# A change to a kernel

A Trainium2 kernel in raw Bass. Each change is traced through the code before it is run; then its result is given, and at the end why.

## The inputs

From the reference program:

~~~python
kernel_name = 'mk_gps_d2_gnn_r8_9a125d'
~~~

The reference program's inputs, by name, type and shape:

~~~text
x: float32 [384, 1024]
src: int32 [6144]
dst: int32 [6144]
edge_type_5: int32 [6144]
L0_gnn_edge_type_weights: float32 [4]
L0_gnn_wq: float32 [1024, 1024]
L0_gnn_bq: float32 [1024]
L0_gnn_wk: float32 [1024, 1024]
L0_gnn_bk: float32 [1024]
L0_gnn_wv: float32 [1024, 1024]
L0_gnn_bv: float32 [1024]
L0_gnn_wiq: float32 [1024, 1024]
L0_gnn_biq: float32 [1024]
L0_gnn_wik: float32 [1024, 1024]
L0_gnn_bik: float32 [1024]
L0_gnn_wiv: float32 [1024, 1024]
L0_gnn_biv: float32 [1024]
L0_gnn_wo: float32 [1024, 1024]
L0_gnn_bo: float32 [1024]
L0_mix_Wq: float32 [1024, 512]
L0_mix_Wk: float32 [1024, 512]
L0_mix_Wv: float32 [1024, 512]
L0_mix_Wo: float32 [512, 1024]
L0_mix_bo: float32 [1024]
L0_ffn_w1: float32 [512, 1024]
L0_ffn_b1: float32 [512]
L0_ffn_w2: float32 [1024, 512]
L0_ffn_b2: float32 [1024]
L1_gnn_W1: float32 [1024, 512]
L1_gnn_b1: float32 [512]
L1_gnn_Wg: float32 [4, 1024, 1]
L1_gnn_bg: float32 [4, 1]
L1_mix_Wq: float32 [1024, 1024]
L1_mix_bq: float32 [1024]
L1_mix_Wk: float32 [1024, 1024]
L1_mix_bk: float32 [1024]
L1_mix_Wv: float32 [1024, 1024]
L1_mix_bv: float32 [1024]
L1_mix_Wp: float32 [1024, 1024]
L1_mix_bp: float32 [1024]
L1_ffn_gate_W: float32 [1024, 8]
L1_ffn_W1: float32 [8, 1024, 256]
L1_ffn_b1: float32 [8, 256]
L1_ffn_W2: float32 [8, 256, 1024]
L1_ffn_b2: float32 [8, 1024]
~~~

## The kernel

This version passes the check below. Parts that the changes do not touch are left out, as marked.

~~~python
import concourse.bass as bass
from concourse import mybir
import math
from contextlib import ExitStack
F32 = mybir.dt.float32
F32R = mybir.dt.float32r
BF16 = mybir.dt.bfloat16
F16 = mybir.dt.float16
I32 = mybir.dt.int32
U32 = mybir.dt.uint32
ALU = mybir.AluOpType
ACT = mybir.ActivationFunctionType
X = mybir.AxisListType.X
P = 128
N = 384
NT = N // P
D = 1024
KD = D // P
# ... lines 19 to 21 left out
E = 6144
EC = E // P
NTYPE = 4
HOPS = 4
EXPERTS, EHID = 8, 256
HALF = 512
EPS = 1e-5
# ... lines 29 to 37 stand in the diff
ROWS = {}
_at = 0
for _n, _l in (("biv", D), ("bo", D), ("mix_bo", D), ("ffn_b1", HID), ("ffn_b2", D), ("gnn_b1", HID),
# ... lines 41 to 50 left out
COLS = {"v1": 0, "q1": 8, "k1": 16, "q2": 24, "k2": 32, "e1": 40}
def schedule():
    steps, units = [], []
    def unit(name, i):
        steps.append(("unit", len(units), name, i))
        units.append((name, i))
    def run(name, a, b):
# ... lines 58 to 81 stand in the diff
    run("q1", 0, 2)
    steps.append(("mix0_kT", (0, 1)))
    run("q1", 2, 3)
    steps.append(("mix0_kT", (2,)))
    run("q1", 3, 4)
    steps.append(("mix0_context",))
    run("q1", 4, 6)
    steps.append(("mix0_qT", (0, 1)))
    run("q1", 6, 7)
    steps.append(("mix0_qT", (2, 3)))
    run("q1", 7, 8)
# ... lines 93 to 99 stand in the diff
    steps.append(("scores", 0))
    steps.append(("scores", 1))
    steps.append(("exps", 0))
# ... lines 103 to 155 left out
    after = {1: [("hop_dot", 0)], 3: [("hop_row", 0), ("hop_mul", 0)], 4: [("hop_msg", 0), *exps("q", 0, 0)],
             5: [*exps("q", 0, 1), *ends("q", 0, 0)], 6: [("hop_sum", 0), *exps("q", 0, 2), *ends("q", 0, 1), ("hop_dot", 1)],
             7: ends("q", 0, 2), 8: [("hop_row", 1), *exps("k", 0, 0), ("hop_mul", 1)],
             9: [("hop_msg", 1), *exps("k", 0, 1), *ends("k", 0, 0)],
             10: [("queries", 0), *exps("k", 0, 2), *ends("k", 0, 1)],
             11: [("hop_sum", 1), ("queries", 1), *ends("k", 0, 2)], 12: [("hop_dot", 2)],
# ... lines 162 to 211 left out
    steps = list(steps)
# ... lines 213 to 232 left out
def plan_banks():
    uses, fulls, where = [0] * 8, [0] * 8, {}
    def product(name, bank, unit=None):
        uses[bank] += 1
        if unit is None:
            fulls[bank] += 1
            where[name] = (bank, uses[bank], None, fulls[bank])
        else:
            where[name] = (bank, uses[bank], "unit", unit + 1)
    single = group = 0
    for s in STEPS:
        kind = s[0]
        if kind == "unit":
# ... lines 246 to 252 stand in the diff
                    product(f"{name}.{i}", i % 6 if name == "e1" else single % 6, u)
                    single += 1
            else:
                per = NODE_MAJOR[name][1]
                if i % per == 0:
                    for t in range(NT):
                        b = {("wo", 0): (0, 6, 1), ("e2", 0): (4, 5, 0), ("e2", 8): (1, 2, 3)}.get((name, i), tuple(range(
# ... lines 260 to 273 stand in the diff
            for k in range(KD):
                product(f"{s[1]}.{k}", (0, 6, 1, 2, 3, 4, 5, 7)[k] if s[1] == "xn1" else k)
        elif kind == "transpose_y":
            for k in range(2 * s[1], 2 * s[1] + 2):
                product(f"y.{k}", 6 + k % 2)
        elif kind == "degree":
            product("degree", 7)
        elif kind == "norm":
            product("norm", 7)
        elif kind == "mix0_kT":
            for t in s[1]:
                product(f"kn.{t}", 6 + t % 2)
        elif kind == "mix0_context":
            product("mix_context", 7)
# ... lines 288 to 342 left out
def gps_kernel(nc, weights, x_in, edges, rows, cols, tiny, w1_in, w2_in, gate_in, eb2_in, out):
    with ExitStack() as ctx:
        def sem(name):
            return ctx.enter_context(nc.semaphore(name))
        base = (nc.sbuf_base + 63) // 64 * 64
        fence = ctx.enter_context(nc.sbuf_tensor("fence", [P, (nc.sbuf_usable_end - nc.sbuf_base) // 4 - 16], F32))
        del fence
        def at(name, shape, dt, kib):
            return nc.alloc_sbuf_tensor_at(name, shape, dt, offset=base + int(kib * 1024))
        XA, R0, R1, R2, R3, AT, MASK, CNT, RAWS, HIS, LOS, ROWS_AT, SMALL = (
# ... lines 353 to 358 left out
        mask = at("mask", [P, NT, N], F32, MASK)
        count = at("count", [P, NT, N], F32, CNT)
        def pair(name, chunks, width, kib):
            return at(name, [P, 2, chunks, width], F32R, kib)
        TT = {"xn1": pair("xn1T", KD, N, R0), "v1": pair("v1T", KD, N, R1), "q1": pair("q1T", KD, N, R1),
              "k1": pair("k1T", KD, N, R3), "o": pair("oT", KD, N, R0), "mixo": pair("mixoT", KH, N, XA),
# ... lines 365 to 390 stand in the diff
        qcat = at("qcat", [P, 2, 2, N], F32R, AT)
        kcat = at("kcat", [P, 2, 2, N], F32R, AT + 6)
        prob = at("prob", [P, 2, NT, N], F32, AT + 12)
# ... lines 394 to 399 left out
        mkn = at("mkn", [P, 2, NT, HID], F32R, R3)
        mvn = at("mvn", [P, 2, NT, HID], F32R, R3 + 12)
# ... lines 402 to 449 left out
        ones = at("ones", [P, P], F32, SMALL + 0.75)
# ... lines 451 to 453 left out
        w8 = at("w8", [P, 3, 4], F32, SMALL + 1.625)
        stats = at("stats", [P, NT, 2, 6], F32, SMALL + 1.6875)
        mv = at("mv", [P, NT, 2], F32, SMALL + 1.875)
# ... lines 457 to 463 left out
        top1 = at("top1", [P, 2, NT], F32, SMALL + 2.125)
        rsum = at("rsum", [P, 2, NT], F32, SMALL + 2.1875)
        nmax = at("nmax", [P, 2, NT], F32, SMALL + 2.25)
        mk_s = at("mk_s", [P, 3, KH], F32, SMALL + 2.3125)
        h8 = at("h8", [P, NT, 8], F32, SMALL + 2.375)
        q_s = at("q_s", [P, 8, NT], F32, SMALL + 2.5)
        w_s = at("w_s", [P, 2, 2], F32, SMALL + 2.625)
        aij = at("aij", [P, 2, NT], F32, SMALL + 2.6875)
        den = at("den", [P, 6], F32, SMALL + 2.75)
        k8 = at("k8", [P, NT, 8], F32, SMALL + 2.8125)
        span = at("span", [P, 2, 2, NT], F32, SMALL + 2.9375)
# ... lines 475 to 482 stand in the diff
        raw_landed = [sem(f"raw_landed{r}") for r in range(RAW)]
        hi_split = sem("hi_split")
# ... lines 485 to 489 left out
        bo_added, b2_landed, x1_added, bp_added = (sem(n) for n in ("bo_added", "b2_landed", "x1_added", "bp_added"))
        x_tile = [sem(f"x_tile{t}") for t in range(NT)]
# ... lines 492 to 503 stand in the diff
        v_ones = sem("v_ones")
        node_split = sem("node_split")
# ... lines 506 to 534 left out
        def out_of(name):
            return bank[WHERE[name][0]]
        def wait_bank(pe, name):
            b, n, _, _ = WHERE[name]
            if n > 1:
                pe.wait_ge(bank_emptied[b], n - 1)
        def wait_full(eng, name):
            b, _, by, n = WHERE[name]
            eng.wait_ge(unit_done if by else bank_full[b], n)
        def full(ins, name):
            ins.then_inc(bank_full[WHERE[name][0]], 1)
        def wait_emptied(eng, name):
            b, n, _, _ = WHERE[name]
            eng.wait_ge(bank_emptied[b], n)
        def emptied(ins, name):
            ins.then_inc(bank_emptied[WHERE[name][0]], 1)
# ... lines 551 to 574 left out
        def _(sp):
            sp.dma_start(edge_i[:], edges).then_inc(edges_landed, 16)
# ... lines 577 to 587 left out
            for s in STEPS:
                if s[0] == "unit":
# ... lines 590 to 602 left out
                    if (name, i) == ("g1", 1):
                        load_row("wg0", lambda: wait_emptied(sp, "v2.1.2"))
# ... lines 605 to 638 left out
        def _(pool):
            pn = [0]
            def link(ins):
                pn[0] += 1
                ins.then_inc(p_chain, 1)
                pool.wait_ge(p_chain, pn[0])
            link(pool.memset(minus_round[:], -ROUND))
            pool.memset(minus_half[:], -0.5).then_inc(consts, 1)
            link(pool.memset(ident[:], 0.0))
            link(pool.affine_select(out=ident[:], in_=ident[:], compare_op=ALU.not_equal, fill=1.0, base=0,
                                    pattern=[[-1, P]], channel_multiplier=1))
# ... lines 650 to 664 stand in the diff
            def norm_power():
                for t in range(NT):
                    pool.wait_ge(ln_stats, NT * lns[0] + t + 1)
                    ins = pool.tensor_tensor(rstd[:, t:t + 1], var[:, t:t + 1], minus_half[:, 0:1], ALU.pow)
                    if lns[0] in (0, 2) and t < NT - 1:
                        link(ins)
                        ins = pool.tensor_scalar(shift[:, 1, t:t + 1], mv[:, t, 0:1], rstd[:, t:t + 1], -1.0, ALU.mult, ALU.mult)
                    ins.then_inc(ln_rstd, 1)
                lns[0] += 1
# ... lines 674 to 701 stand in the diff
                if s[0] == "in_stats":
                    t = s[1]
                    pool.wait_ge(in_var, t + 1)
                    link(pool.tensor_scalar(power_in[:, t:t + 1], mv[:, t, 1:2], 1.0 + EPS, EPS * EPS, ALU.mult, ALU.add))
# ... lines 706 to 712 left out
                if s[0] == "x_out":
# ... lines 714 to 716 left out
                    pool.tensor_scalar(shift[:, 1, t:t + 1], mv[:, t, 0:1], rstd[:, t:t + 1], -1.0, ALU.mult,
# ... lines 718 to 724 left out
                        own, other = slice(64 * r, 64 * r + 64), slice(64 - 64 * r, 128 - 64 * r)
                        pool.dma_start(f(kcat[other, r]), f(kcat[own, r])).then_inc(k_twice, 16)
# ... lines 727 to 736 stand in the diff
                        add_row("bo", t, base1).then_inc(bo_added, 16)
                    pool.wait_ge(bo_added, 16 * NT)
# ... lines 739 to 760 left out
                if s[0] == "gate":
# ... lines 762 to 764 left out
                    pool.tensor_copy(expert[:], expert_i[:]).then_inc(consts, 1)
# ... lines 766 to 768 left out
        def _(act):
# ... lines 770 to 797 left out
            def soft_exp(name, c, t):
# ... lines 799 to 804 left out
                for j in range(nh):
                    hs = slice(j * DH, (j + 1) * DH)
                    act.activation(dst[:, hs], src[:, hs], ACT.Exp, bias=h8[:, t, j:j + 1],
                                   accum_out=k8[:, t, j:j + 1]).then_inc(q_exp, 1)
            for t in range(NT - 1):
                act.wait_ge(ln_rstd, t + 1)
                act.activation(xn1[:, t], x_sb[:, t], ACT.Identity, bias=shift[:, 1, t:t + 1],
                               scale=rstd[:, t:t + 1]).then_inc(xn1_ready, 1)
            split_up_to(0)
            for s in EVAC_STEPS:
                kind = s[0]
# ... lines 816 to 822 stand in the diff
                    if s[1] == "xn4":
                        for t in range(NT - 1):
# ... lines 825 to 829 left out
                    for k in range(KD):
                        chunk_hi(s[1], k, f"{s[1]}.{k}")
                    if s[1] == "xn1":
# ... lines 833 to 838 left out
                if kind == "unit":
# ... lines 840 to 842 left out
                    if name in ("v1", "q1", "k1"):
                        if (name, i) == ("q1", 0):
                            wait_unit(act, "v2", 7)
# ... lines 846 to 857 left out
                    if name == "mk":
                        act.wait_ge(mk_max, i + 1)
                        emptied(act.activation(ekT[:, i], out_of(f"mk.{i}")[:, 0:N], ACT.Exp, bias=mk_s[:, 0, i:i + 1],
                                               accum_out=mk_s[:, 1, i:i + 1]), f"mk.{i}")
                    if name in NODE_MAJOR and i % NODE_MAJOR[name][1] == NODE_MAJOR[name][1] - 1:
                        c = i // NODE_MAJOR[name][1]
                        for t in range(NT):
                            pr = f"{name}.{c}.{t}"
                            sl = slice(c * HALF, (c + 1) * HALF)
                            if name == "v2":
                                wait_emptied(act, pr)
                                hi_part(v2[:, 0, t, sl], v2f[:, t, sl])
                            if name == "v":
# ... lines 871 to 877 stand in the diff
                if kind in ("ahead", "ahead_hi"):
                    split_up_to(split[0])
# ... lines 880 to 907 left out
                if kind == "exps":
                    h = s[1]
                    act.wait_ge(s_max, h + 1)
                    for t in range(NT):
                        act.activation(prob[:, h % 2, t], prob[:, h % 2, t], ACT.Exp, scale=0.125,
                                       bias=nmax[:, h % 2, t:t + 1], accum_out=rsum[:, h % 2, t:t + 1]).then_inc(s_exp, 1)
# ... lines 914 to 921 left out
                if kind == "attend":
                    h = s[1]
                    hs = slice(64 * (h % 2), 64 * (h % 2) + 64)
                    if h == 0:
                        wait_unit(act, "k1", 7)
                    hi_part(TT["o"][hs, 0, h // 2], out_of(f"attend.{h}")[hs, 0:N], f"attend.{h}")
                if kind == "ffn_abs":
# ... lines 929 to 931 left out
                    act.activation(dst[:].rearrange("p a b -> p (a b)"), src[:], ACT.Abs,
                                   accum_out=w_s[:, 0, w:w + 1]).then_inc(w_abs, 1)
                if kind == "w_cast":
# ... lines 935 to 937 left out
                    act.wait_ge(consts, 7)
                    act.activation(dst[:].rearrange("p a b -> p (a b)"), src[:], ACT.Identity,
                                   bias=minus_round[:]).then_inc(w_quant, 1)
                if kind == "gelu_table":
                    act.wait_ge(consts, 7)
# ... lines 943 to 958 left out
                if kind == "square":
# ... lines 960 to 963 left out
                    act.activation(junk[:, 0:HID], hn[:, t], ACT.Square, accum_out=h_s[:, 0, t:t + 1]).then_inc(sq_ready, 1)
# ... lines 965 to 988 left out
                if kind == "hop_row":
# ... lines 990 to 992 left out
                    for t in range(NT):
                        ins = act.activation(msg[:, t], out_of(f"ai.{n}")[:, 0:N], ACT.Tanh, bias=aij[:, 1, t:t + 1])
# ... lines 995 to 1030 left out
        def _(dve):
            vn, hi, split, late = [0], [0], [0], []
            def link(ins):
                vn[0] += 1
                ins.then_inc(v_chain, 1)
                dve.wait_ge(v_chain, vn[0])
            def note(ins):
                vn[0] += 1
                ins.then_inc(v_chain, 1)
            def noted():
                dve.wait_ge(v_chain, vn[0])
            def lo_part(dst, src, hi_ap, name=None, col=None):
                hi[0] += 1
                dve.wait_ge(act_hi, hi[0])
                if col is None:
                    ins = dve.tensor_tensor(dst, src, f(hi_ap), ALU.subtract)
                else:
                    ins = dve.scalar_tensor_tensor(dst, src, bias[:, col:col + 1], f(hi_ap), ALU.add, ALU.subtract)
# ... lines 1049 to 1051 left out
            def split_unit(u):
                dve.wait_ge(hi_split, u + 1)
                dve.tensor_tensor(w_lo[:, u % RING], raw[:, u % RAW], f(w_hi[:, u % RING]),
                                  ALU.subtract).then_inc(unit_split, 1)
# ... lines 1056 to 1065 left out
            def tile_stats(t):
# ... lines 1067 to 1069 left out
                dve.tensor_scalar(var[:, t:t + 1], mv[:, t, 1:2], EPS, None, ALU.add).then_inc(ln_stats, 1)
# ... lines 1071 to 1092 left out
            def soft_end(name, c, t):
# ... lines 1094 to 1097 left out
                ins = dve.reciprocal(k8[:, t], k8[:, t])
# ... lines 1099 to 1112 left out
            def wo_out(c, t):
                pr = f"wo.{c}.{t}"
                sl = slice(c * HALF, (c + 1) * HALF)
                dve.wait_ge(base1_ready, 16 * NT)
                wait_full(dve, pr)
                emptied(dve.tensor_tensor_reduce(out=base1[:, t, sl], in0=out_of(pr)[:], in1=base1[:, t, sl],
                                                 scale=1.0, scalar=-3.0e38, op0=ALU.add, op1=ALU.max,
                                                 accum_out=span[:, 0, c, t:t + 1]), pr)
# ... lines 1121 to 1124 left out
            def expert_split(i):
                e = i // 2
                tile = TT["h_a"] if i < KD else TT["h_b"]
# ... lines 1128 to 1134 left out
                dve.tensor_tensor(tile[:, 1, i % KD], hf[:, i % 2], f(tile[:, 0, i % KD]), ALU.subtract).then_inc(h_scaled, 1)
            def dead_edges(q, first=0, end=4):
                pr = f"keys.{q}"
# ... lines 1138 to 1173 stand in the diff
                for c in range(2):
# ... lines 1175 to 1185 stand in the diff
                    if s[1] == 0:
# ... lines 1187 to 1197 stand in the diff
                        link(dve.tensor_tensor(w8[:, 2], w8[:, 2], w8[:, 0], ALU.add))
                        dve.tensor_scalar(w8[:, 2], w8[:, 2], 8.0, None, ALU.mult).then_inc(w8_ready, 1)
                        dve.wait_ge(w8_ready, 1)
                        link(dve.tensor_scalar(value[:], cls[:], 0.0, w8[:, 2, 0:1], ALU.is_equal, ALU.mult))
                        for k in range(1, NTYPE):
                            link(dve.tensor_scalar(chosen[:], cls[:], float(k), w8[:, 2, k:k + 1], ALU.is_equal, ALU.mult))
                            ins = dve.tensor_tensor(value[:], value[:], chosen[:], ALU.add)
                            if k == NTYPE - 1:
                                ins.then_inc(valued, 1)
                            else:
                                link(ins)
                if kind == "transpose":
                    for k in range(KD):
                        chunk_lo(s[1], k, f"{s[1]}.{k}")
                        if s[1] == "xn1" and k == 0:
                            split_up_to(0)
                    split_up_to(AHEAD - 1 if s[1] == "xn1" else late.pop())
# ... lines 1215 to 1232 stand in the diff
                if kind == "norm":
                    wait_full(dve, "norm")
                    for t in range(NT):
                        ins = dve.scalar_tensor_tensor(count[:, t], count[:, t], dis[:, 1, t:t + 1], out_of("norm")[:, 0:N],
                                                       ALU.mult, ALU.mult)
                        if t == NT - 1:
                            emptied(ins, "norm")
                if kind == "unit":
# ... lines 1241 to 1248 left out
                    if name in ("q2", "k2"):
                        for r in range(2):
# ... lines 1251 to 1253 left out
                            src, high, low = ((qcat[own, i % 2, r], qcat[other, i % 2, r]) if name == "q2" else
                                              (kcat[own, r, 0], kcat[own, r, 1])), None, None
                            high, low = src
                            ins = dve.scalar_tensor_tensor(low, out_of(f"{name}.{i}")[own, 0:N],
# ... lines 1258 to 1261 left out
                            elif name == "k2":
                                ins.then_inc(k_half, 1)
                    if (name, i) == ("q", 0):
                        wait_emptied(dve, f"ffn_o.{NT - 1}.1")
                        dve.memset(f(ctx1[:]), 0.0).then_inc(ctx_f, 1)
                        dve.tensor_copy(v_hi[:, :, :, P:P + 2].rearrange("p t j c -> p (t j) c"),
                                        ones[:, 0:2 * NT * KH].rearrange("p (j c) -> p j c", c=2)).then_inc(v_ones, 1)
                    if name == "mk":
                        wait_full(dve, f"mk.{i}")
                        dve.tensor_reduce(mk_s[:, 0, i:i + 1], out_of(f"mk.{i}")[:, 0:N], X, ALU.max,
                                          negate=True).then_inc(mk_max, 1)
                    if name in NODE_MAJOR and i % NODE_MAJOR[name][1] == NODE_MAJOR[name][1] - 1:
                        c = i // NODE_MAJOR[name][1]
                        sl = slice(c * HALF, (c + 1) * HALF)
                        if name in ("v2", "v"):
# ... lines 1277 to 1281 left out
                                emptied(dve.tensor_tensor(v2f[:, t, sl] if name == "v2" else vf[:, t], out_of(pr)[:],
                                                          row(rw, c * HALF, (c + 1) * HALF), ALU.add), pr)
                            for t in range(NT):
                                wait_emptied(dve, f"{name}.{c}.{t}")
                                if name == "v2":
                                    low, high, src = v2[:, 1, t, sl], v2[:, 0, t, sl], v2f[:, t, sl]
                                else:
                                    low, high, src = v_lo[:, t], v_hi[:, t, :, 0:P], vf[:, t].rearrange("p (j c) -> p j c", c=P)
                                lo_part(low, src, high).then_inc(node_split, 1)
# ... lines 1291 to 1323 left out
                if kind == "mix0_context":
                    wait_emptied(dve, "mk.3")
# ... lines 1326 to 1349 left out
                if kind == "scores":
                    h = s[1]
                    b = h % 2
                    if h == 0:
                        dve.wait_ge(mask_ready, 16)
# ... lines 1355 to 1386 left out
                if kind == "ffn_mean":
# ... lines 1388 to 1395 left out
                    dve.tensor_scalar(raw_w[:], raw_w[:], -1.0, ROUND, ALU.max, ALU.add).then_inc(w_unit, 1)
                if kind == "in_stats":
# ... lines 1398 to 1400 left out
                    dve.bn_aggr(mv[:, t], stats[:, t]).then_inc(in_var, 1)
# ... lines 1402 to 1415 left out
                if kind == "in_round":
                    t = s[1]
                    dve.wait_ge(in_nat, t + 1)
                    dve.tensor_scalar(xq[:, t], xn2[:, t], ROUND, ROUND, ALU.add, ALU.subtract).then_inc(in_quant, 1)
# ... lines 1420 to 1437 left out
                if kind == "h_round":
                    t = s[1]
                    dve.wait_ge(sq_ready, t + 1)
                    dve.tensor_scalar(hn[:, t], hn[:, t], h_s[:, 5, t:t + 1], ROUND, ALU.mult, ALU.add).then_inc(h_rounded, 1)
# ... lines 1442 to 1470 left out
                if kind == "hop_dot":
# ... lines 1472 to 1475 left out
                    for t in range(NT):
                        for j in range(2):
                            dve.wait_ge(v_chain, vn[0] - (t + j > 0))
                            note(dve.tensor_tensor_reduce(out=gjunk[:, j], in0=g[:, t], in1=row(f"wg{n}", j * HID, (j + 1) * HID),
                                                          scale=1.0, scalar=0.0, op0=ALU.mult, op1=ALU.add,
                                                          accum_out=aij[:, j, t:t + 1]))
                    noted()
                    dve.tensor_scalar(aij[:, 1], aij[:, 1], tiny_sb[:, 4 + n:5 + n], None, ALU.add).then_inc(aij_ready, 1)
                if kind == "hop_mul":
                    wait_emptied(dve, f"ai.{s[1]}")
                    dve.tensor_tensor(msg[:], msg[:], count[:], ALU.mult).then_inc(msg_f, 1)
# ... lines 1487 to 1502 left out
                if kind == "context":
                    dve.wait_ge(ctx_f, 1)
                    for b in range(2):
# ... lines 1506 to 1510 left out
                        for r in range(2):
                            hs = slice(64 * r, 64 * r + 64)
                            note(dve.tensor_tensor(ctx1[hs, 1, js, hs], src[hs, :, hs], f(ctx1[hs, 0, js, hs]), ALU.subtract))
                            ins = dve.tensor_tensor(ctx1[hs, 1, js, P + r], src[hs, :, P], f(ctx1[hs, 0, js, P + r]),
# ... lines 1515 to 1539 left out
                if kind == "gate_weights":
                    dve.wait_ge(gate_hi, 1)
                    dve.tensor_tensor(gate2[:, :, EXPERTS:2 * EXPERTS], gate[:].rearrange("p (k e) -> p k e", e=EXPERTS),
                                      f(gate2[:, :, 0:EXPERTS]), ALU.subtract).then_inc(gate_ready, 1)
# ... lines 1544 to 1548 left out
                if kind == "gate_pick":
                    link(dve.memset(cw[:], 0.0))
                    dve.wait_ge(consts, 8)
# ... lines 1552 to 1573 left out
                if kind == "gate_rows":
                    low = slice(64, 96)
# ... lines 1576 to 1579 left out
                if kind == "eb2":
                    dve.wait_ge(eb2_hi, 1)
                    low = slice(32, 64)
                    dve.tensor_tensor(eb2_parts[low], eb2[low], f(eb2_parts[low]), ALU.subtract).then_inc(eb2_ready, 1)
        @block.tensor
        def _(pe):
# ... lines 1586 to 1596 left out
            def transposes(name, srcs):
# ... lines 1598 to 1600 left out
                full(last, name)
            def spread(name, col):
                wait_bank(pe, name)
                for t in range(NT):
# ... lines 1605 to 1611 stand in the diff
                pr = f"keys.{q}"
                wait_bank(pe, pr)
                for j in range(4):
                    c = 4 * q + j
                    for h in range(2):
                        last = pe.matmul(out_of(pr)[:, j * P:(j + 1) * P], key_part[:, h, c:c + 1].to_broadcast([P, P]),
                                         ident_h[:], start=(h == 0), stop=(h == 1))
# ... lines 1619 to 1644 stand in the diff
                        keys(0)
                    for t, k in [(t, k) for t in range(NT) for k in range(KD - 1)] + [(t, KD - 1) for t in range(NT)]:
                        if k == 0 and t < NT - 1:
                            pe.wait_ge(xn1_ready if s[1] == "xn1" else xn4_ready, t + 1)
                        elif k == 0:
                            pe.wait_ge(nat_ready, n + t + 1)
# ... lines 1651 to 1654 left out
                        if t == NT - 1:
                            full(last, pr)
                if kind == "transpose_y":
                    pe.wait_ge(y_ready, (NT + 1) * (s[1] // 2 + 1))
# ... lines 1659 to 1665 stand in the diff
                            last = pe.matmul(out_of("degree")[:, 2 * c:2 * c + 2], count[:, r, c * P:(c + 1) * P], ones[:, 0:2],
                                             start=(r == 0), stop=(r == NT - 1))
                    full(last, "degree")
                if kind == "norm":
                    pe.wait_ge(dis_ready, 1)
                    spread("norm", lambda t: dis[:, 1, t:t + 1])
# ... lines 1672 to 1770 left out
                if kind == "mix0_kT":
                    wait_emptied(pe, "mk.3")
                    for t in s[1]:
                        transposes(f"kn.{t}", [ekT[:, j, t * P:(t + 1) * P] for j in range(KH)])
                if kind == "mix0_context":
# ... lines 1776 to 1778 left out
                    wait_emptied(pe, "mv.0.2")
# ... lines 1780 to 2034 left out
~~~

## The check

Each version is built for the chip and then run in the instruction-level simulator with its race detector on. The run must end, and the outputs must be finite and agree with the reference within bounds. A version can fail by a data race, a semaphore race, a deadlock, NaN or inf, wrong values, a read of memory that it has not written, or a refusal by the build. The simulator fills memory that was never written with NaN and refuses most reads of bytes that still belong to an earlier tile. The race detector takes semaphore waits and drains, with what follows from them, as order. Queue order serves between TensorE's matmuls and transposes, except in the row-tile case below; on another engine it does not order a compute instruction's write after an earlier compute instruction's read, whatever the distance. It also counts as data races, when nothing orders them, two engines on one PSUM bank and 32-partition quadrant, reads included; two matmuls from different row tiles of one tiling mode into one bank and quadrant; and two Pool instructions in which different Q7 cores both read or both write the same 16 partitions, the cores being counted from each operand's start partition. A wait on an engine's compute instruction covers its earlier compute instructions. Most reads of SBUF or PSUM bytes last written under another tensor's name are refused, padding included.

## Change 1, to the kernel above

~~~diff
--- before.py
+++ after.py
@@ -29,9 +29,8 @@
 CLIP = 1e-5
 ROUND = 12582912.0
 NO_EDGE = -1.0e30
-FOLD, DIGIT = N // 2, 4096.0
+LATER = 4096.0
 GROUPS = EC // 4
-EARLY = 4
 LATE, BEHIND = 5, 9
 RAW, RING, AHEAD = 3, 4, 3
 TILED = RING
@@ -58,24 +57,13 @@
         for i in range(a, b):
             unit(name, i)
     steps.append(("transpose", "xn1"))
-    for i in range(GROUPS):
-        run("v1", i, i + 1) if i < KD else run("mk", i - KD, i - KD + 1)
-        if i:
-            steps.append(("graph", i - 1))
-        if i < GROUPS - 1:
-            steps.append(("edges", i))
-        if i == GROUPS - 2:
-            steps.append(("edges", GROUPS - 1))
-    steps.append(("graph", GROUPS - 1))
-    steps.append(("counts",))
-    run("v2", 0, 4)
-    for k in range(NTYPE):
-        run("v2", 4 + k, 5 + k)
-    run("mv", 0, 1)
-    steps.append(("degree",))
-    run("mv", 1, 3)
-    steps.append(("norm",))
-    run("mv", 3, 4)
+    q = 0
+    for n in range(KD + 4 + 8):
+        run("v1", n, n + 1) if n < KD else run("mk", n - KD, n - KD + 1) if n < KD + 4 else run("v2", n - KD - 4, n - KD - 3)
+        if q < GROUPS and n == 3 * q // 2:
+            steps.append(("edges", q))
+            q += 1
+    run("mv", 0, 4)
     run("mq", 0, 4)
     steps.extend([("soft_exp", "mq", 0, 0), ("ahead",), ("soft_exp", "mq", 0, 1), ("soft_end", "mq", 0, 0),
                   ("soft_exp", "mq", 0, 2), ("soft_end", "mq", 0, 1), ("soft_end", "mq", 0, 2)])
@@ -93,7 +81,11 @@
     steps.append(("mix0_out", (0, 1)))
     run("k1", 0, 1)
     steps.append(("mix0_out", (2, 3)))
-    run("k1", 1, 8)
+    run("k1", 1, 6)
+    steps.append(("degree",))
+    run("k1", 6, 7)
+    steps.append(("norm",))
+    run("k1", 7, 8)
     unit("k2", 0)
     unit("q2", 0)
     steps.append(("first_k", "q2", 1))
@@ -246,7 +238,7 @@
             _, u, name, i = s
             if name in FEATURE_MAJOR:
                 if name in ("v1", "mk"):
-                    product(f"{name}.{i}", (0, 6, 1, 2)[i % 4], u)
+                    product(f"{name}.{i}", i % 3, u)
                 elif name in ("q2", "k2"):
                     product(f"{name}.{i}", {("k2", 0): 1, ("k2", 1): 1, ("q2", 0): 4, ("q2", 2): 1}.get((name, i), 0), u)
                 else:
@@ -260,14 +252,9 @@
                             3 * (group % 2), 3 * (group % 2) + 3)))[t]
                         product(f"{name}.{i // per}.{t}", b, UNIT_OF[(name, i + per - 1)] if t == NT - 1 else None)
                     group += 1
-        elif kind == "graph":
-            if s[1] + 1 < GROUPS - 1:
-                product(f"keys.{s[1] + 1}", 7)
-            if s[1] == GROUPS - 3:
-                product(f"keys.{GROUPS - 1}", 7)
-            if s[1] == GROUPS - 1:
-                for t in range(NT):
-                    product(f"count.{t}", 3 + t)
+        elif kind == "edges":
+            if s[1] + 1 < GROUPS:
+                product(f"keys.{s[1] + 1}", 7 - (s[1] + 1) % 2)
         elif kind == "transpose":
             if s[1] == "xn1":
                 product("keys.0", 7)
@@ -365,26 +352,18 @@
               "xn3": pair("xn3T", KD, N, R0), "q1T": pair("qT_l1", KH, N, R3 + 12), "y": at("yT", [P, KD, 2, N], F32R, R1).rearrange("p k a n -> p a k n"),
               "xn4": pair("xn4T", KD, N, R0), "h_a": pair("hT_a", KD, N, R1), "h_b": pair("hT_b", KD, N, R3)}
         xn1 = at("xn1_nat", [P, NT, D], F32, R2 + 10)
-        onehot = at("onehot", [P, 8, 3, N], BF16, R3 + 2)
         edge_i = at("edge_i", [P, 3, EC], I32, R2)
         edge_f = at("edge_f", [P, 3, EC], F32, R2 + 1)
-        key = at("key", [P, EC], F32, R2 + 2)
+        key = at("key", [P, EC], F32, R3)
         four0 = at("four0", [P, EC], F32, R2 + 2.25)
         cls = at("cls", [P, EC], F32, R2 + 2.5)
-        dead = at("dead", [P, EC], F32, R2 + 3)
-        flat = at("flat", [P, EC], F32, R2 + 2.75)
-        spare = at("spare", [P, EC], F32, R2 + 3.25)
-        beyond = at("beyond", [P, 1], F32, R2 + 3.5)
-        beyond_i = at("beyond_i", [P, 1], I32, R2 + 3.53125)
+        flat = at("flat", [P, EC], F32, R3 + 0.25)
+        spare = at("spare", [P, EC], F32, R3 + 0.5)
+        beyond = at("beyond", [P, 4], F32, R3 + 0.75)
+        beyond_i = at("beyond_i", [P, 4], I32, R3 + 0.78125)
+        same = at("same", [P, 2, 4 * P], F32, R3 + 2)
+        later = at("later", [P, 7 * P], F32, R3 + 6)
         chosen = at("chosen", [P, EC], F32, R2 + 8)
-        upper = at("upper", [P, EC], F32, R2 + 3.75)
-        folded = at("folded", [P, EC], F32, R2 + 9.625)
-        digit = at("digit", [P, EC], F32, R2 + 9.8125)
-        packed = at("packed", [P, 2, N], F32, R3 + 20.5)
-        same = at("same", [P, 2, P], F32, R2 + 4)
-        later = at("later", [P, P], F32, R2 + 5)
-        node_i = at("node_i", [P, N], I32, R2 + 5.5)
-        node = at("node", [P, N], F16, R2 + 7)
         key_part = at("key_part", [P, 2, EC], F16, R2 + 9.25)
         v2f = at("v2f", [P, NT, D], F32, AT + 18)
         v2 = at("v2", [P, 2, NT, D], F32R, R2)
@@ -475,8 +454,12 @@
         power_in = at("power_in", [P, NT], F32, SMALL + 3)
         place = at("place", [P, EC + NT], I32, SMALL + 3.75)
         value = at("value", [P, EC], F32, SMALL + 4)
-        table = nc.dram_tensor("edge_table", (N * N + P, 1), F32, kind="Internal").ap()
-        table_tiles = table[0:N * N].rearrange("(t p m) o -> p t (m o)", p=P, m=N)
+        total = at("total", [P, EC], F32, SMALL + 4.25)
+        def table(name):
+            return nc.dram_tensor(name, (N * N + 4 * P, 1), F32, kind="Internal").ap()
+        def tiles_of(tab):
+            return tab[0:N * N].rearrange("(t p m) o -> p t (m o)", p=P, m=N)
+        mask_table, count_table = table("mask_table"), table("count_table")
         bank = [ctx.enter_context(nc.psum_tensor(f"bank{b}", [P, 512], F32)) for b in range(8)]
         bank_full = [sem(f"bank_full{b}") for b in range(8)]
         bank_emptied = [sem(f"bank_emptied{b}") for b in range(8)]
@@ -492,12 +475,11 @@
         small_landed = sem("small_landed")
         edges_landed = sem("edges_landed")
         consts = sem("consts")
-        onehots = sem("onehots")
-        onehots_used = sem("onehots_used")
         key_ready = sem("key_ready")
         w8_exp, w8_ln, w8_neg, w8_one, w8_ready = (sem(n) for n in ("w8_exp", "w8_ln", "w8_neg", "w8_one", "w8_ready"))
         mask_ready = sem("mask_ready")
-        table_clear, placed, valued, scattered = (sem(n) for n in ("table_clear", "placed", "valued", "scattered"))
+        mask_clear, count_clear, placed, valued = (sem(n) for n in ("mask_clear", "count_clear", "placed", "valued"))
+        scattered, summed = sem("scattered"), sem("summed")
         ln_stats, ln_rstd, nat_ready = sem("ln_stats"), sem("ln_rstd"), sem("nat_ready")
         xn1_ready, xn4_ready = sem("xn1_ready"), sem("xn4_ready")
         counted, dis_ready = sem("counted"), sem("dis_ready")
@@ -650,15 +632,6 @@
             pool.tensor_copy(ident_b[:], ident[:]).then_inc(consts, 1)
             link(pool.memset(ones[:], 1.0))
             pool.tensor_copy(ident_h[:], ident[:]).then_inc(consts, 1)
-            pool.affine_select(out=later[:], in_=ones[:], compare_op=ALU.is_gt, fill=0.0, base=0,
-                               pattern=[[1, P]], channel_multiplier=-1).then_inc(consts, 1)
-            link(pool.iota(node_i[:], pattern=[[1, N]], base=0, channel_multiplier=0))
-            pool.tensor_copy(node[:], node_i[:]).then_inc(consts, 1)
-            link(pool.iota(beyond_i[:], pattern=[[1, 1]], base=N * N, channel_multiplier=1))
-            pool.tensor_copy(beyond[:], beyond_i[:]).then_inc(consts, 1)
-            for t in range(NT):
-                ins = pool.iota(place[:, EC + t:EC + t + 1], pattern=[[1, 1]], base=t * P * (N + 1), channel_multiplier=N + 1)
-            ins.then_inc(consts, 1)
             def power(dst, src, scale, n):
                 link(pool.tensor_scalar(dst, src, scale, EPS, ALU.mult, ALU.add))
                 return pool.tensor_tensor(dst, dst, minus_half[:, 0:n], ALU.pow)
@@ -674,28 +647,46 @@
             def add_row(name, t, dst):
                 o, n = ROWS[name]
                 return pool.dma_start(dst[:, t], rows[o:o + n].partition_broadcast(P), accum_op=ALU.add)
-            def scatter(n, src):
-                pool.indirect_dma_start(table[:, :], bass.IndirectOffsetOnAxis(ap=place[:, n:n + 1].bitcast(U32), axis=0),
-                                        src, None).then_inc(scattered, 16)
-            def scatter_group(q):
-                pool.wait_ge(placed, q + 1)
-                for c in range(4 * q, 4 * q + 4):
-                    pool.wait_ge(scattered, 16 * (NT + c))
-                    scatter(c, value[:, c:c + 1])
+            def scatter(tab, n, src, **how):
+                return pool.indirect_dma_start(tab[:, :], bass.IndirectOffsetOnAxis(ap=place[:, n:n + 1].bitcast(U32), axis=0),
+                                               src, None, **how)
             lns = [0]
             norm_power()
             link(pool.memset(mask[:], 8 * NO_EDGE))
-            pool.dma_start(table_tiles, mask[:]).then_inc(table_clear, 16)
+            pool.dma_start(tiles_of(mask_table), mask[:]).then_inc(mask_clear, 16)
+            link(pool.memset(later[:], LATER))
+            pool.affine_select(out=later[:], in_=later[:], compare_op=ALU.is_gt, fill=1.0, base=-3 * P,
+                               pattern=[[1, 7 * P]], channel_multiplier=-1).then_inc(consts, 1)
+            link(pool.iota(beyond_i[:], pattern=[[P, 4]], base=N * N, channel_multiplier=1))
+            pool.tensor_copy(beyond[:], beyond_i[:]).then_inc(consts, 1)
+            for t in range(NT):
+                ins = pool.iota(place[:, EC + t:EC + t + 1], pattern=[[1, 1]], base=t * P * (N + 1), channel_multiplier=N + 1)
+                if t:
+                    ins.then_inc(consts, 1)
+            link(pool.memset(count[:], 0.0))
+            pool.dma_start(tiles_of(count_table), count[:]).then_inc(count_clear, 16)
             for s in STEPS:
                 if s == ("edges", 0):
-                    pool.wait_ge(table_clear, 16)
+                    pool.wait_ge(mask_clear, 16)
                     pool.wait_ge(w8_ready, 1)
                     pool.wait_ge(consts, 7)
                     for t in range(NT):
-                        scatter(EC + t, w8[:, 2, NTYPE - 1:NTYPE])
+                        scatter(mask_table, EC + t, w8[:, 2, NTYPE - 1:NTYPE]).then_inc(scattered, 16)
+                    pool.wait_ge(count_clear, 16)
                     pool.wait_ge(valued, 1)
-                if s[0] == "edges" and s[1] < EARLY:
-                    scatter_group(s[1])
+                    for q in range(GROUPS):
+                        pool.wait_ge(placed, q + 1)
+                        pool.wait_ge(scattered, 16 * (NT + 4 * q))
+                        for c in range(4 * q, 4 * q + 4):
+                            scatter(mask_table, c, value[:, c:c + 1]).then_inc(scattered, 16)
+                        if q:
+                            pool.wait_ge(summed, 16 * 4 * q)
+                        for c in range(4 * q, 4 * q + 4):
+                            scatter(count_table, c, total[:, c:c + 1], compute_op=ALU.add).then_inc(summed, 16)
+                    pool.wait_ge(scattered, 16 * (NT + EC))
+                    pool.dma_start(mask[:], tiles_of(mask_table)).then_inc(mask_ready, 16)
+                    pool.wait_ge(summed, 16 * EC)
+                    pool.dma_start(count[:], tiles_of(count_table)).then_inc(counted, 16)
                 if s[:2] == ("transpose", "xn4"):
                     lns[0] += 1
                     norm_power()
@@ -727,10 +718,6 @@
                 if s[0] == "degree":
                     wait_emptied(pool, "degree")
                     pool.tensor_tensor(dis[:, 1], dis[:, 0], minus_half[:, 0:NT], ALU.pow).then_inc(dis_ready, 1)
-                    for q in range(EARLY, GROUPS):
-                        scatter_group(q)
-                    pool.wait_ge(scattered, 16 * (NT + EC))
-                    pool.dma_start(mask[:], table_tiles).then_inc(mask_ready, 16)
                 if s[0] == "attend" and s[1] == H0 - 1:
                     pool.wait_ge(x_landed, 16)
                     for t in range(NT):
@@ -816,7 +803,7 @@
                 if s == ("edges", 0):
                     act.wait_ge(w8_neg, 1)
                     act.activation(w8[:, 1], w8[:, 0], ACT.Exp).then_inc(w8_exp, 1)
-                if s == ("graph", 0):
+                if s == ("edges", 1):
                     act.wait_ge(w8_one, 1)
                     act.activation(w8[:, 2], w8[:, 1], ACT.Ln).then_inc(w8_ln, 1)
                 if kind == "transpose":
@@ -871,7 +858,7 @@
                                 wait_emptied(act, pr)
                                 hi_part(v_hi[:, t, :, 0:P], vf[:, t].rearrange("p (j c) -> p j c", c=P))
                             if name == "mv":
-                                act.wait_ge(counted, NT)
+                                act.wait_ge(placed, GROUPS)
                                 hi_part(mvn[:, 0, t], out_of(pr)[:], pr)
                     if name == "e1" and i >= BEHIND:
                         expert(i)
@@ -1138,36 +1125,27 @@
                 wait_full(dve, pr)
                 for j in range(first, end):
                     c = 4 * q + j
-                    ins = dve.scalar_tensor_tensor(same[:, c % 2], out_of(pr)[:, j * P:(j + 1) * P], key[:, c:c + 1],
-                                                   later[:], ALU.is_equal, ALU.mult, accum_out=dead[:, c:c + 1])
+                    ins = dve.scalar_tensor_tensor(same[:, c % 2], out_of(pr)[:], key[:, c:c + 1],
+                                                   later[:, (3 - j) * P:(7 - j) * P], ALU.is_equal, ALU.mult,
+                                                   accum_out=total[:, c:c + 1])
                     if j == 3:
                         emptied(ins, pr)
                         wait_emptied(dve, pr)
                     else:
                         link(ins)
             def edge_group(q):
-                if q:
-                    dead_edges(q)
+                dead_edges(q)
                 noted()
                 sl = slice(4 * q, 4 * q + 4)
-                link(dve.tensor_scalar(spare[:, sl], dead[:, sl], 0.0, beyond[:], ALU.is_gt, ALU.mult))
+                link(dve.scalar_tensor_tensor(spare[:, sl], total[:, sl], LATER, beyond[:], ALU.is_ge, ALU.mult))
                 dve.tensor_tensor(place[:, sl], spare[:, sl], flat[:, sl], ALU.max).then_inc(placed, 1)
-                for j in range(4):
-                    c = 4 * q + j
-                    if c >= 8:
-                        dve.wait_ge(onehots_used, c - 7)
-                    dve.tensor_scalar(onehot[:, c % 8, 0], node[:], edge_f[:, 0, c:c + 1], None, ALU.is_equal)
-                    dve.tensor_scalar(onehot[:, c % 8, 1, 0:FOLD], node[:, 0:FOLD], folded[:, c:c + 1], digit[:, c:c + 1],
-                                      ALU.is_equal, ALU.mult).then_inc(onehots, 1)
             dve.wait_ge(edges_landed, 16)
             link(dve.tensor_copy(edge_f[:], edge_i[:]))
             link(dve.scalar_tensor_tensor(key[:], edge_f[:, 1], 1.0 / 512, edge_f[:, 0], ALU.mult, ALU.add))
             dve.tensor_copy(key_part[:, 0], edge_f[:, 0])
             dve.tensor_scalar(key_part[:, 1], edge_f[:, 1], 1.0 / 512, None, ALU.mult).then_inc(key_ready, 1)
-            note(dve.tensor_scalar(upper[:], edge_f[:, 1], float(FOLD), None, ALU.is_ge))
             link(dve.tensor_scalar(four0[:], edge_f[:, 2], 0.0, 4.0, ALU.is_equal, ALU.mult))
-            note(dve.scalar_tensor_tensor(folded[:], upper[:], -float(FOLD), edge_f[:, 1], ALU.mult, ALU.add))
-            note(dve.tensor_scalar(digit[:], upper[:], DIGIT - 1.0, 1.0, ALU.mult, ALU.add))
+            note(dve.scalar_tensor_tensor(flat[:], edge_f[:, 0], float(N), edge_f[:, 1], ALU.mult, ALU.add))
             note(dve.scalar_tensor_tensor(cls[:], edge_f[:, 2], -1.0, four0[:], ALU.add, ALU.add))
             for t in range(NT):
                 dve.wait_ge(x_tile[t], 16)
@@ -1175,11 +1153,7 @@
                     half_stats(x_sb, t, c)
                 tile_stats(t)
             dve.wait_ge(key_ready, 1)
-            dve.wait_ge(consts, 7)
-            dead_edges(0, 0, 1)
-            note(dve.scalar_tensor_tensor(flat[:], edge_f[:, 0], float(N), edge_f[:, 1], ALU.mult, ALU.add))
             layer_norm(x_sb, xn1, NT - 1)
-            dead_edges(0, 1, 4)
             for s in EVAC_STEPS:
                 kind = s[0]
                 if kind == "edges":
@@ -1187,11 +1161,11 @@
                         dve.wait_ge(small_landed, 32)
                         link(dve.tensor_scalar(w8[:, 2], tiny_sb[:, 0:4], -1.0, None, ALU.mult))
                         dve.tensor_tensor(w8[:, 0], tiny_sb[:, 0:4], w8[:, 2], ALU.min).then_inc(w8_neg, 1)
-                    edge_group(s[1])
-                if kind == "graph":
-                    if s[1] == 0:
+                        dve.wait_ge(consts, 7)
+                    if s[1] == 1:
                         dve.wait_ge(w8_exp, 1)
                         dve.tensor_scalar(w8[:, 1], w8[:, 1], 1.0, None, ALU.add).then_inc(w8_one, 1)
+                    edge_group(s[1])
                     if s[1] == 1:
                         dve.wait_ge(w8_ln, 1)
                         link(dve.tensor_scalar(w8[:, 0], tiny_sb[:, 0:4], 0.0, None, ALU.max))
@@ -1215,18 +1189,6 @@
                 if kind == "transpose_y":
                     for k in range(2 * s[1], 2 * s[1] + 2):
                         chunk_lo("y", k, f"y.{k}")
-                if kind == "counts":
-                    for t in range(NT):
-                        pr = f"count.{t}"
-                        wait_full(dve, pr)
-                        src, high, low = out_of(pr)[:, 0:N], packed[:, 0], packed[:, 1]
-                        link(dve.tensor_scalar(high, src, 1.0 / DIGIT, -0.375, ALU.mult, ALU.add))
-                        link(dve.tensor_scalar(high, high, ROUND, ROUND, ALU.add, ALU.subtract))
-                        note(dve.tensor_tensor(count[:, t, FOLD:N], high[:, 0:FOLD], high[:, FOLD:N], ALU.add))
-                        emptied(dve.scalar_tensor_tensor(low, high, -DIGIT, src, ALU.mult, ALU.add), pr)
-                        wait_emptied(dve, pr)
-                        dve.tensor_tensor(count[:, t, 0:FOLD], low[:, 0:FOLD], low[:, FOLD:N], ALU.add).then_inc(counted, 1)
-                        dve.wait_ge(counted, t + 1)
                 if kind == "degree":
                     wait_full(dve, "degree")
                     emptied(dve.tensor_scalar(dis[:, 0], out_of("degree")[:, 0:2 * NT:2], 1.0, None, ALU.max), "degree")
@@ -1605,7 +1567,7 @@
                     last = pe.matmul(out_of(name)[:, t * P:(t + 1) * P], col(t).to_broadcast([P, P]), ident[:],
                                      start=True, stop=True)
                 full(last, name)
-            pe.wait_ge(consts, 4)
+            pe.wait_ge(consts, 3)
             pe.wait_ge(key_ready, 1)
             nats = {"xn1": (xn1, 0), "xn4": (xn4, 2 * NT)}
             def keys(q):
@@ -1619,26 +1581,8 @@
                 full(last, pr)
             for s in STEPS:
                 kind = s[0]
-                if kind == "graph":
-                    if s[1] == 0:
-                        pe.wait_ge(consts, 7)
-                        for t in range(NT):
-                            wait_bank(pe, f"count.{t}")
-                    if s[1] + 1 < GROUPS - 1:
-                        keys(s[1] + 1)
-                    for c in range(4 * s[1], 4 * s[1] + 4):
-                        pe.wait_ge(onehots, c + 1)
-                        for t in range(NT):
-                            src = onehot[:, c % 8, 0, t * P:(t + 1) * P]
-                            half = 2 * c // EC * FOLD
-                            b = pe.matmul(bank[3 + t][:, half:half + FOLD], src, onehot[:, c % 8, 1, 0:FOLD],
-                                          start=(c % (EC // 2) == 0), stop=(c % (EC // 2) == EC // 2 - 1))
-                            if c == EC - 1:
-                                full(b, f"count.{t}")
-                        if c < EC - 1:
-                            b.then_inc(onehots_used, 1)
-                    if s[1] == GROUPS - 3:
-                        keys(GROUPS - 1)
+                if kind == "edges" and s[1] + 1 < GROUPS:
+                    keys(s[1] + 1)
                 if kind == "transpose":
                     src, n = nats[s[1]]
                     if s[1] == "xn1":
@@ -1659,7 +1603,7 @@
                     for k in range(2 * s[1], 2 * s[1] + 2):
                         transposes(f"y.{k}", [qf[:, t, k * P:(k + 1) * P] for t in range(NT)])
                 if kind == "degree":
-                    pe.wait_ge(counted, NT)
+                    pe.wait_ge(counted, 16)
                     wait_bank(pe, "degree")
                     for c in range(NT):
                         for r in range(NT):
~~~

### Trace

1. Hunks in order.
 - Constants: FOLD, DIGIT and EARLY go; LATER = 4096.
 - Schedule: `graph` and `counts` go; `edges` is spread over v1, mk and v2; `degree` and `norm` move into k1.
 - Banks: v1/mk use `i % 3`; keys alternate between banks 7 and 6; count products go.
 - Tensors: onehot, packed, node and others go. `key`, `flat`, `spare`, `beyond`, `same`, `later` sit in R3. `key_part` stays at R2 + 9.25.
 - `total`; two DRAM tables of N*N + 4P rows; semaphores `mask_clear`, `count_clear`, `summed`.
 - Pool: constants move after `norm_power`; all scatters run at ("edges", 0); `degree` loses its scatters.
 - ACT: the Ln moves to ("edges", 1); mv waits `placed` instead of `counted`.
 - DVE: `dead_edges` becomes 512 wide; one-hots and counts go.
 - PE: `consts` 3; `keys(s[1] + 1)` at each `edges`; `degree` waits `counted` 16.

2. Schedule by hand. GROUPS = 48 / 4 = 12 and the loop runs n = 0..19. `n == 3 * q // 2` places edges 0..11 at n = 0, 1, 3, 4, 6, 7, 9, 10, 12, 13, 15, 16. Units are v1 for n = 0..7, mk for 8..11 and v2 for 12..19. So edges 8 and 9 follow v2 units 0 and 1, edges 10 follows v2 unit 3, and edges 11 follows v2 unit 4. Formerly every group ended before v2 began.

3. Banks. keys.0 is in bank 7, keys.1 in 6, up to keys.11 in 6. v1 and mk use 0..2, and the printed default for v2 gives 0..2 then 3..5. `wait_bank` orders reuse in each bank, and keys.11 waits for keys.9 to be emptied, which DVE does at edges 9. No bank has two live owners here.

4. Constants. Increments are minus_half 1, ident_b 2, ident_h 3, `later` 4, `beyond` 5, and place for t = 1, 2 giving 6 and 7. PE needs only the identities and `ones`, whose memset comes before ident_h's increment, so 3 suffices. DVE takes `consts` 7 at edges 0, after `layer_norm`; Pool's `norm_power` needs DVE's statistics, which come before. No cycle: Pool does not need the edges to raise `consts`.

5. Arithmetic of `later`. The select keeps LATER where m − 3P − p > 0, else 1. With the slice starting at (3 − j)P, column i keeps it where i > jP + p, so for later edges of the group. `total` is the group's equal-key count, plus 4095 for each later twin. Without a later twin it is at most 512 < 4096, and with one it is at least 4097. Only the last duplicate survives, carrying the group's count. In `scalar_tensor_tensor(spare[:, sl], total[:, sl], LATER, beyond[:], ...)` shapes are [P, 4] throughout. Dead rows get N*N + 128j + p, distinct and inside N*N + 512 rows.

6. Scatters. Before group q, `scattered` 16 * (3 + 4q) is the complete sum of what was issued, and `summed` 16 * 4q likewise. Inside a group the indices are unique, and the Trainium skill on DMA asks that an accumulating DMA wait for the earlier one's semaphore on the same bytes. Group 0 has `count_clear`; group 1 waits 64, group 11 waits 704. The last loads wait for 816 and 768. These counts match.

7. Do the dead rows of `count_table` hold anything before the add? `tiles_of` clears only 0:N*N, so rows above are unwritten when `compute_op=ALU.add` reads them. With random edges a few later twins per group are plausible, so this is a possible read of unwritten DRAM. Nothing loads those rows back. Whether the simulator objects to an add into a discarded row is not shown, so it stays a secondary risk.

8. Handshakes for w8. ACT's Exp at edges 0 follows `w8_neg`; DVE at edges 1 waits `w8_exp` and raises `w8_one` before `edge_group(1)`; ACT's Ln follows `w8_one`; DVE then waits `w8_ln`. Pool blocks on `w8_ready`, which DVE raises at edges 1; edges 0 and 1 of the other engines need nothing that Pool does after this wait. No deadlock.

9. R3. `same` spans 2..6 KiB and `later` 6..9.5 KiB; mvn is at 12..24. `placed` ≥ 12 in ACT covers DVE's earlier reads before mv, and mkn and k1T come later in the schedule. Within R3 the tables are safe.

10. R2, now that v2 overlaps the edge work in time. `v2 = at("v2", [P, 2, NT, D], F32R, R2)`: the high half of tile t begins at R2 + 4t KiB, and column half c adds 2 KiB. For c = 0, t = 2 it is R2 + 8 to R2 + 10. `key_part` is [P, 2, 48] F16 at R2 + 9.25, 192 bytes, wholly inside. `edge_f`, `cls` and `chosen` also lie in R2, but their last printed reads are at the start or at edges 1; `key` and `flat`, read every group, were moved.

11. Who still reads `key_part`? PE, in `keys`: `key_part[:, h, c:c + 1].to_broadcast([P, P])`. keys(9) and keys(10) are issued at edges 8 and 9, before v2 unit 3. keys(11) is issued at ("edges", 10), after v2 unit 3, the unit that ends column half 0 (8 units for 2 halves, so 4 per half).

12. Who writes v2 there? ACT, at the evacuation of v2 unit 3: `wait_emptied(act, pr)` then `hi_part(v2[:, 0, t, sl], v2f[:, t, sl])`. The wait is met by DVE's add, whose `wait_full` for v2.0.2 asks for `unit_done` of that unit. PE raises that on a unit matmul, before keys(11). So ACT's wait covers PE only up to the unit.

13. Could another line order keys(11) before the ACT write? The full mark of keys.11 is waited for by DVE in `dead_edges(11)`, at edges 11, after unit 4 and so after this evacuation. `wait_bank` for keys.11 makes PE wait for keys.9, the opposite direction. `placed` 12 is awaited by ACT only at mv. The construction of EVAC_STEPS is left out, but bringing edges 10 forward would cover keys(10) only, not keys(11). No printed wait closes it.

14. Consequence. PE's reads of `key_part` columns 44..47 and ACT's write at R2 + 8..10 are unordered across two engines. If ACT is first, keys.11 is garbage, or the read is refused as bytes last written under another name. If PE is first, the order is luck, and the detector counts it all the same.

15. Moved reads of `count`: PE's `degree` waits `counted` 16, and the `norm` write of `count` follows through bank 7, so that chain holds.

16. Weighing. The unordered pair on `key_part` exists on every schedule; the unwritten extra rows of `count_table` are an uncertain second. The forecast is a data race between PE's keys(11) and ACT's high part of v2.0.2.

Verdict before the run: it fails with a data race (chance of passing: 13 in 100).

### Result

The version deadlocked.

~~~text
DeadlockException: Deadlock detected!
simulate(): machine quiescent with 24 timeline(s) still parked — deadlock:
  core 0 I-1034: parked on SemWait { wait: SyncWait { sync_type: semaphore, id: 107, ant_name: Some("bank_full7"), wait_mode: sem_ge_imm, wait_value: Some(2), wait_reg: None }, receive_overhead_ns: 8 }
  core 0 I-187: parked on SemWait { wait: SyncWait { sync_type: semaphore, id: 120, ant_name: Some("unit_split"), wait_mode: sem_ge_imm, wait_value: Some(2), wait_reg: None }, receive_overhead_ns: 0 }
  core 0 I-2359: parked on SemWait { wait: SyncWait { sync_type: semaphore, id: 122, ant_name: Some("act_hi"), wait_mode: sem_ge_imm, wait_value: Some(8), wait_reg: None }, receive_overhead_ns: 7 }
[cut]
~~~

## Trying a fix

The message, cut after three waits, shows `bank_full7` >= 2, `unit_split` >= 2 and `act_hi` >= 8. Bank 7 holds `keys.0` and then `xn1.7`, so full 2 is `xn1.7`. PE's `wait_bank` for it needs one emptying, that of `keys.0`. The change removed `dead_edges(0, 0, 1)` and `dead_edges(0, 1, 4)` before DVE's loop and made `edge_group(0)` do that work, after `transpose`. There DVE waits for `act_hi` 8, which ACT raises only once `xn1.7` is full: a cycle. The `unit_split` wait likely starves on DVE's later `split_up_to(AHEAD - 1 ...)`. A repair must empty `keys.0` before the transpose step, as soon as `later` exists; rebanking would disturb the plan. The patch also mends trace steps 10 to 14, `key_part` under `v2`, and step 7, unwritten rows of `count_table`.

~~~diff
--- before.py
+++ after.py
@@ -365,5 +365,5 @@
         later = at("later", [P, 7 * P], F32, R3 + 6)
         chosen = at("chosen", [P, EC], F32, R2 + 8)
-        key_part = at("key_part", [P, 2, EC], F16, R2 + 9.25)
+        key_part = at("key_part", [P, 2, EC], F16, R3 + 10)
         v2f = at("v2f", [P, NT, D], F32, AT + 18)
         v2 = at("v2", [P, 2, NT, D], F32R, R2)
@@ -666,4 +666,6 @@
             link(pool.memset(count[:], 0.0))
             pool.dma_start(tiles_of(count_table), count[:]).then_inc(count_clear, 16)
+            pool.dma_start(count_table[N * N:N * N + 4 * P].rearrange("(p m) o -> p (m o)", m=4),
+                           count[:, 0, 0:4]).then_inc(count_clear, 16)
             for s in STEPS:
                 if s == ("edges", 0):
@@ -673,5 +675,5 @@
                     for t in range(NT):
                         scatter(mask_table, EC + t, w8[:, 2, NTYPE - 1:NTYPE]).then_inc(scattered, 16)
-                    pool.wait_ge(count_clear, 16)
+                    pool.wait_ge(count_clear, 32)
                     pool.wait_ge(valued, 1)
                     for q in range(GROUPS):
@@ -1135,5 +1137,6 @@
                         link(ins)
             def edge_group(q):
-                dead_edges(q)
+                if q:
+                    dead_edges(q)
                 noted()
                 sl = slice(4 * q, 4 * q + 4)
@@ -1155,4 +1158,6 @@
             dve.wait_ge(key_ready, 1)
             layer_norm(x_sb, xn1, NT - 1)
+            dve.wait_ge(consts, 7)
+            dead_edges(0)
             for s in EVAC_STEPS:
                 kind = s[0]
@@ -1162,5 +1167,4 @@
                         link(dve.tensor_scalar(w8[:, 2], tiny_sb[:, 0:4], -1.0, None, ALU.mult))
                         dve.tensor_tensor(w8[:, 0], tiny_sb[:, 0:4], w8[:, 2], ALU.min).then_inc(w8_neg, 1)
-                        dve.wait_ge(consts, 7)
                     if s[1] == 1:
                         dve.wait_ge(w8_exp, 1)
~~~

DVE now empties `keys.0` before it needs `xn1.7`. PE fills `keys.0` first, and Pool reaches `consts` 7 after statistics that DVE has already given, so no new cycle appears. `key_part` at R3 + 10 lies above `later`, which ends at 9.5, and below `mvn` at 12. The second clear raises `count_clear` to 32, which Pool awaits. The risks are left-out users of R3, of `count` or of the step order, which the deadlock may have hidden. Chance of passing: 70 in 100.

The patched version passed the check.

The run confirms that emptying `keys.0` before the loop ends the deadlock; the patched version was not run on a chip. This cures the cycle and keeps the new tables and schedule. Its wait for `consts` 7 also covers `beyond` and `place`, whereas `later` needs only 4. The try's "must empty `keys.0` before the transpose step" is too strict: by the waits it is enough that DVE empties `keys.0` before its own wait for `act_hi` 8 inside that step. The `unit_split` reading guesses at left-out lines. The `key_part` and `count_table` hunks were not tested alone. R3 + 10 also lies in `mkn`'s range, used later.

## Why change 1 failed

The rule comes from the code: each engine runs its waits in program order, and `wait_bank` lets PE write a bank again only after the previous product's consumer has emptied it. That consumer must therefore come, in its own order, before its first wait for the later product.

Before the change, the two early `dead_edges` calls emptied `keys.0` ahead of DVE's first wait for `xn1.7`. The semaphore cycle would hang a chip too.

The trace in hindsight. Step 3 stops short. Its "`wait_bank` orders reuse in each bank" is true, but that ordering is the wait that hangs. The step listed v1, mk, v2 and keys but left out the xn1 products, and never asked where DVE empties keys.0. No step took up the two removed `dead_edges(0, ...)` calls. Printed code pointed to it: the tuple ends in 7, keys(0) precedes the transposes, `if q:` is gone from `edge_group`, and `chunk_lo` for `transpose` precedes edges 0. The bodies of `chunk_hi` and `chunk_lo` are left out; the parked waits for `bank_full7` 2 and `act_hi` 8 fit their part in the cycle, while PE's own wait on bank 7 is not among the three waits shown. Step 8's "No deadlock" looked only at the w8 handshakes and Pool.

The `key_part` race of steps 10 to 14 is consistent with the printed addresses, but no run shows it: the deadlock came first, and the patched version no longer has that overlap. Step 16's forecast of a data race names the wrong failure, and its "exists on every schedule" is too strong, since the failing version reaches no v2 unit. Step 7's unwritten `count_table` rows are cleared in the patched version, so its pass does not tell whether the simulator would have objected to them.

To carry over. When a change delays the read that empties a PSUM bank, list every product planned in that bank. Check that the consumer is not first asked, in its own program order, for a later product that waits for that emptying, directly or through another engine's semaphore, as DVE was here through `act_hi`.
